# A change to a kernel

A Trainium2 kernel in raw Bass. Each change is traced through the code before it is run; then its result is given, and at the end why.

## The inputs

From the reference program:

~~~python
kernel_name = 'mk_seq_preln_d4_jaxref_r8_ba65c3'
~~~

The reference program's inputs, by name, type and shape:

~~~text
L0_attn_query: float32 [8, 512, 128]
L0_attn_Wq: float32 [128, 128]
L0_attn_bq: float32 [128]
L0_attn_Wk: float32 [128, 128]
L0_attn_bk: float32 [128]
L0_attn_Wv: float32 [128, 128]
L0_attn_bv: float32 [128]
L0_attn_Wo: float32 [128, 128]
L0_attn_bo: float32 [128]
L0_attn_temperature: float32 []
L0_attn_landmark_idx: int32 [64]
L0_ffn_w_gate_w: float32 [128, 8]
L0_ffn_w_gate_b: float32 [8]
L0_ffn_W1: float32 [8, 128, 32]
L0_ffn_b1: float32 [8, 32]
L0_ffn_W2: float32 [8, 32, 128]
L0_ffn_b2: float32 [8, 128]
L1_attn_w_qkv: float32 [128, 192]
L1_attn_w_o: float32 [128, 128]
L1_ffn_Ws1: float32 [128, 512]
L1_ffn_bs1: float32 [512]
L1_ffn_Ws2: float32 [256, 128]
L1_ffn_bs2: float32 [128]
L1_ffn_We1: float32 [12, 128, 768]
L1_ffn_be1: float32 [12, 768]
L1_ffn_We2: float32 [12, 384, 128]
L1_ffn_be2: float32 [12, 128]
L1_ffn_Wr: float32 [128, 12]
L1_ffn_br: float32 [12]
L2_attn_W_in: float32 [128, 384]
L2_attn_W_ctrl: float32 [128, 136]
L2_attn_b_ctrl: float32 [136]
L2_attn_w_q: float32 [128, 1, 4]
L2_attn_w_k: float32 [128, 1, 4]
L2_attn_w_v: float32 [128, 1, 4]
L2_attn_W_out: float32 [128, 128]
L2_attn_b_out: float32 [128]
L2_attn_ramp_logit: float32 [128]
L2_ffn_router_w: float32 [8, 128]
L2_ffn_wg: float32 [8, 128, 512]
L2_ffn_wu: float32 [8, 128, 512]
L2_ffn_wd: float32 [8, 512, 128]
L3_attn_Wqkv: float32 [128, 384]
L3_attn_Wout: float32 [128, 128]
L3_ffn_router_weight: float32 [8, 128]
L3_ffn_router_bias: float32 [8]
L3_ffn_gate_up_proj: float32 [8, 512, 128]
L3_ffn_gate_up_proj_bias: float32 [8, 512]
L3_ffn_down_proj: float32 [8, 128, 256]
L3_ffn_down_proj_bias: float32 [8, 128]
~~~

## The kernel

This version passes the check below. Parts that the changes do not touch are left out, as marked.

~~~python
from contextlib import ExitStack
import numpy as np
import concourse.bass as bass
from concourse import mybir
F32 = mybir.dt.float32
I32 = mybir.dt.int32
U32 = mybir.dt.uint32
BF16 = mybir.dt.bfloat16
ALU = mybir.AluOpType
ACT = mybir.ActivationFunctionType
AX = mybir.AxisListType
P = 128
D = 128
BATCH, SEQ = 8, 512
N = BATCH * SEQ
TILES = N // P
BLK = 512
NBLK = N // BLK
TPB = BLK // P
# ... lines 20 to 22 left out
class Core:
    def __init__(self, nc, ctx):
        self.nc, self.ctx, self.sems = nc, ctx, []
        self.x = self.sb("x", [P, TILES, D])
        self.xT = self.sb("xT", [P, N])
        self.ident = self.sb("ident", [P, P])
# ... lines 29 to 32 left out
        self.table_filled = nc.alloc_semaphore("table_filled")
    def sb(self, name, shape, dt=F32, ctx=None):
        return (ctx or self.ctx).enter_context(self.nc.sbuf_tensor(name, shape, dt))
    def ps(self, name, shape, dt=F32, ctx=None):
        return (ctx or self.ctx).enter_context(self.nc.psum_tensor(name, shape, dt))
    def sem(self, name):
        s = self.nc.alloc_semaphore(name)
        self.sems.append(s)
        return s
# ... lines 42 to 45 left out
    def dram(self, name, shape, dt=F32):
        return self.nc.dram_tensor(name, shape, dt, kind="Internal").ap()
def start(core, x_in):
    nc = core.nc
    loaded, filled, zeroed = core.sem("x_loaded"), core.sem("ident_filled"), core.sem("zeroed")
    with nc.Block() as block:
        @block.sync
        def _(sp):
            sp.dma_start(core.x[:, :, :], x_in.rearrange("(t p) d -> p t d", p=P)).then_inc(loaded, 16)
            sp.wait_ge(zeroed, 1)
            sp.dma_start(core.table_x[0:1, :], core.zeros[0:1, 0:D]).then_inc(core.table_filled, 16)
            sp.dma_start(core.table_y[0:1, :], core.zeros[0:1, 0:D]).then_inc(core.table_filled, 16)
            sp.dma_start(core.table_x[1:TABLE_ROWS, :].rearrange("(p n k) d -> p n (k d)", p=P, k=4),
                         core.zeros[:, :].rearrange("p (o k) -> p o k", o=1)
                         .to_broadcast([P, (TABLE_ROWS - 1) // P // 4, 4 * D])).then_inc(core.table_filled, 16)
            sp.wait_ge(loaded, 16)
        @block.gpsimd
        def _(pool):
            pool.memset(core.zeros[:, :], 0.0).then_inc(zeroed, 1)
            pool.memset(core.ident[:, :], 0.0).then_inc(filled, 1)
            pool.memset(core.neghalf[:, :], -0.5)
# ... lines 67 to 81 stand in the diff
    xn_ready, turned = core.sem(name + "_xn_ready"), core.sem(name + "_turned")
    copied = core.sem(name + "_copied")
    with ExitStack() as ctx:
        if combined is not None:
            slots, weights, table_rows = combined
            fetched = [core.sem(f"{name}_fetched{b}") for b in range(NBLK)]
# ... lines 88 to 91 left out
        ring = 2 if xn_all is None else NBLK
        xn = core.sb(name + "_xn", [P, 2, TPB, D], ctx=ctx) if xn_all is None \
            else xn_all[:, :, :].rearrange("p (b t) d -> p b t d", t=TPB)
        turn = core.ps(name + "_turn", [P, 2, BLK], ctx=ctx)
        block = ctx.enter_context(nc.Block())
# ... lines 97 to 140 left out
        def _(pe):
            for b in range(NBLK):
                pe.wait_ge(xn_ready, b + 1)
                if b >= 2:
                    pe.wait_ge(copied, b - 1)
                for t in range(TPB):
                    last = pe.transpose(turn[:, b % 2, t * P:(t + 1) * P], xn[:, b % ring, t, :], core.ident[:, :])
                last.then_inc(turned, 1)
        @block.scalar
        def _(act):
# ... lines 151 to 154 left out
            for b in range(NBLK):
# ... lines 156 to 158 left out
                for t in range(TPB):
                    last = act.activation(xn[:, b % ring, t, :], core.x[:, TPB * b + t, :], ACT.Identity,
                                          scale=rstd[:, b % 2, t:t + 1], bias=shift[:, b % 2, t:t + 1])
# ... lines 162 to 165 left out
def add_back(core, name, yT):
    nc = core.nc
    turned, added = core.sem(name + "_turned"), core.sem(name + "_added")
    with ExitStack() as ctx:
        turn = core.ps(name + "_turn", [P, 4, TPB, P], ctx=ctx)
        block = ctx.enter_context(nc.Block())
        @block.tensor
        def _(pe):
            for b in range(NBLK):
                if b >= 4:
                    pe.wait_ge(added, b - 3)
                for t in range(TPB):
                    c = b * BLK + t * P
                    last = pe.transpose(turn[:, b % 4, t, :], yT[:, c:c + P], core.ident[:, :])
                last.then_inc(turned, 1)
        @block.vector
        def _(dve):
            for b in range(NBLK):
                dve.wait_ge(turned, b + 1)
                xb = core.x[:, b * TPB:(b + 1) * TPB, :]
                dve.tensor_tensor(xb, xb, turn[:, b % 4, :, :], ALU.add).then_inc(added, 1)
def route(core, name, w_in, b_in, wts, E, K, mode, tau=1.0):
    nc = core.nc
    loaded, logits_ready, biased = core.sem(name + "_loaded"), core.sem(name + "_logits"), core.sem(name + "_biased")
    turned, const_ready = core.sem(name + "_turned"), core.sem(name + "_const")
    shifted, exped = core.sem(name + "_shifted"), core.sem(name + "_exped")
    with ExitStack() as ctx:
        sb = lambda n, s, dt=F32: core.sb(name + "_" + n, s, dt, ctx)
# ... lines 194 to 200 left out
        ps_t = core.ps(name + "_ps_t", [P, 512], ctx=ctx)
        block = ctx.enter_context(nc.Block())
# ... lines 203 to 205 left out
        def _(sp):
            sp.dma_start(w_sb[:, :], w_in).then_inc(loaded, 16)
            if b_in is not None:
                sp.dma_start(b_sb[0:E, :], b_in).then_inc(loaded, 16)
        @block.gpsimd
        def _(pool):
            for e in range(E):
                last = pool.memset(rev[:, e:e + 1], float(E - e))
            last.then_inc(const_ready, 1)
# ... lines 215 to 228 left out
        def _(act):
            act.wait_ge(shifted, 1)
            act.activation(probs[:, :, :], shift[:, :, :], ACT.Exp, scale=1.0 / tau).then_inc(exped, 1)
# ... lines 232 to 298 left out
def keep_best(core, name, wts, keep, group_in, before_in, bits_in, per_batch, times_weight):
    nc = core.nc
    E, HALF, TOP = 8, 2, 32
    ncol = HALF if per_batch else 1
    loaded, turned, rows_ready = core.sem(name + "_loaded"), core.sem(name + "_turned"), core.sem(name + "_rows")
    counted, summed = core.sem(name + "_counted"), core.sem(name + "_summed")
    tallied, spread = core.sem(name + "_tallied"), core.sem(name + "_spread")
    chosen, back = core.sem(name + "_chosen"), core.sem(name + "_back")
    with ExitStack() as ctx:
        sb = lambda n, s, dt=F32: core.sb(name + "_" + n, s, dt, ctx)
        group, before = sb("group", [P, P]), sb("before", [P, P])
        bits = sb("bits", [P, TOP], I32)
        rows, gt, eq, incl = (sb(n, [P, HALF, P]) for n in ("rows", "gt", "eq", "incl"))
# ... lines 312 to 323 left out
        block = ctx.enter_context(nc.Block())
        @block.sync
        def _(sp):
            sp.dma_start(group[:, :], group_in).then_inc(loaded, 16)
            sp.dma_start(before[:, :], before_in).then_inc(loaded, 16)
            sp.dma_start(bits[:, :], bits_in).then_inc(loaded, 16)
# ... lines 330 to 353 left out
        def _(dve):
# ... lines 355 to 360 left out
            def next_bit(i):
# ... lines 362 to 367 left out
                dve.wait_ge(summed, i + 1)
# ... lines 369 to 404 left out
def weight_rows(core, name, wts, E, rows_sb, rows_dram):
    nc = core.nc
    turned, copied, saved = core.sem(name + "_turned"), core.sem(name + "_copied"), core.sem(name + "_saved")
    with ExitStack() as ctx:
        turn = core.ps(name + "_turn", [P, 4, BLK], ctx=ctx)
        block = ctx.enter_context(nc.Block())
        @block.tensor
        def _(pe):
            for b in range(NBLK):
                if b >= 4:
                    pe.wait_ge(copied, b - 3)
                for t in range(TPB):
                    last = pe.transpose(turn[0:E, b % 4, t * P:(t + 1) * P], wts[:, b * TPB + t, :], core.ident[:, :])
                last.then_inc(turned, 1)
        @block.vector
        def _(dve):
            for b in range(NBLK):
                dve.wait_ge(turned, b + 1)
                dve.tensor_copy(rows_sb[0:E, b * BLK:(b + 1) * BLK], turn[0:E, b % 4, :]).then_inc(copied, 1)
        @block.sync
        def _(sp):
            if rows_dram is not None:
# ... lines 427 to 573 stand in the diff
    loaded, up_ready, gelu_done = core.sem(name + "_loaded"), core.sem(name + "_up_ready"), core.sem(name + "_gelu_done")
    act_done, y_ready, added = core.sem(name + "_act_done"), core.sem(name + "_y_ready"), core.sem(name + "_added")
    with ExitStack() as ctx:
        sb = lambda n, s, dt=F32: core.sb(name + "_" + n, s, dt, ctx)
        w1, w2, b1, b2 = sb("w1", [P, C, P]), sb("w2", [P, C, D]), sb("b1", [P, C]), sb("b2", [E, D])
        spread = sb("spread", [P, C, N])
        gelu, act_out = sb("gelu", [P, C, 2, BLK]), sb("act", [P, C, 2, BLK])
        ps_h = core.ps(name + "_ps_h", [P, C, 2, BLK], ctx=ctx)
        ps_y = core.ps(name + "_ps_y", [P, 2, TPB, D], ctx=ctx)
        block = ctx.enter_context(nc.Block())
        @block.sync
        def _(sp):
            sp.dma_start(w1[:, :, :], w1_in).then_inc(loaded, 16)
            sp.dma_start(w2[:, :, :], w2_in).then_inc(loaded, 16)
            sp.dma_start(b1[:, :], b1_in).then_inc(loaded, 16)
            sp.dma_start(b2[:, :], b2_in).then_inc(loaded, 16)
            for e in range(E):
                at = SUB * (e % 4)
                sp.dma_start(spread[at:at + SUB, e // 4, :], rows_dram[e:e + 1, :].to_broadcast([SUB, N]))\
                    .then_inc(loaded, 16)
        ALL = 16 * (4 + E)
        @block.tensor
        def _(pe):
            pe.wait_ge(loaded, ALL)
            def down(b):
                pe.wait_ge(act_done, C * (b + 1))
                if b >= 2:
                    pe.wait_ge(added, b - 1)
                for t in range(TPB):
                    cut = slice(t * P, (t + 1) * P)
                    for c in range(C):
                        pe.matmul(ps_y[:, b % 2, t, :], act_out[:, c, b % 2, cut], w2[:, c, :],
# ... lines 606 to 608 left out
                last.then_inc(y_ready, 1)
# ... lines 610 to 619 left out
        def _(act):
            for b in range(NBLK):
                for c in range(C):
                    act.wait_ge(up_ready, C * b + c + 1)
                    if b >= 2:
                        act.wait_ge(act_done, C * (b - 2) + c + 1)
                    act.activation(gelu[:, c, b % 2, :], ps_h[:, c, b % 2, :], ACT.Gelu, bias=b1[:, c:c + 1])\
                       .then_inc(gelu_done, 1)
        @block.vector
        def _(dve):
            dve.wait_ge(loaded, ALL)
            def add(b):
                dve.wait_ge(y_ready, b + 1)
                xb = core.x[:, b * TPB:(b + 1) * TPB, :]
                dve.tensor_tensor(xb, xb, ps_y[:, b % 2, :, :], ALU.add).then_inc(added, 1)
            for b in range(NBLK):
                for c in range(C):
                    dve.wait_ge(gelu_done, C * b + c + 1)
                    if b >= 2:
                        dve.wait_ge(y_ready, b - 1)
# ... lines 640 to 644 left out
def layer0_ffn(core, A):
    layernorm(core, "l0f_ln")
    with ExitStack() as ctx:
        wts = core.sb("l0f_wts", [P, TILES, 8], ctx=ctx)
        rows = core.sb("l0f_rows", [P, N], ctx=ctx)
        rows_dram = core.dram("l0f_rows_dram", [8, N])
# ... lines 651 to 654 left out
HEADS, HD = 16, 8
# ... lines 656 to 659 left out
def rope_attention(core, name, wqkv_in, wo_in, tables_in, masks_in, identb_in):
    nc = core.nc
    G, KV, PARTS = HEADS // 4, 4, 3
# ... lines 663 to 666 left out
    S = {n: core.sem(f"{name}_{n}") for n in (
        "loaded", "const_ready", "x_var", "xn_ready", "rotated", "split", "scores", "exp_done", "pv_done", "o_copied",
        "work_ready", "work_taken")}
    stacked = [core.sem(f"{name}_stacked{i}") for i in range(2)]
    WORK = {}
    ORDER = {}
# ... lines 673 to 677 left out
        for at in sorted(ORDER[s]):
            WORK[ORDER[s][at]] = len(WORK)
    with ExitStack() as ctx:
        sb = lambda n, s, dt=F32: core.sb(name + "_" + n, s, dt, ctx)
# ... lines 682 to 700 left out
        block = ctx.enter_context(nc.Block())
        live = lambda b: 0 <= b < BATCH
        unit = lambda b, g, u: (b * G + g) * 5 + u
        rows = lambda par, n: slice(64 * par, 64 * par + n)
        steps = range(-3, BATCH + 1)
        turned = ps_w[:, :, :].rearrange("p a c -> p (a c)").bitcast(BF16)
# ... lines 707 to 1034 left out
def alibi_attention(core, name, table_rows, wqkv_in, wo_in, q_rows_in, k_rows_in, masks_in, identb_in):
    nc = core.nc
    G, PAIRS = HEADS // 4, HEADS // 2
    PARTS = 3
    SCALE = float(1.0 / np.sqrt(np.float32(HD)))
    S = {n: core.sem(f"{name}_{n}") for n in (
        "loaded", "const_ready", "combined", "x_var", "xn_ready", "q_split", "k_split", "first_scores", "max_taken", "half_max", "max_split",
        "scores", "exp_done", "pv_done", "o_copied", "work_ready", "work_taken")}
# ... lines 1043 to 1046 left out
    WORK, ORDER = {}, {}
# ... lines 1048 to 1052 left out
        for at in sorted(ORDER[s]):
            WORK[ORDER[s][at]] = len(WORK)
    with ExitStack() as ctx:
        sb = lambda n, s, dt=F32: core.sb(name + "_" + n, s, dt, ctx)
# ... lines 1057 to 1075 left out
        block = ctx.enter_context(nc.Block())
        live = lambda b: 0 <= b < BATCH
        unit = lambda b, g, u: (b * G + g) * 5 + u
        rows = lambda par, n: slice(64 * par, 64 * par + n)
# ... lines 1080 to 1453 left out
LAND, REG = 64, 1e-6
COLS = LAND + HD + 1
# ... lines 1456 to 1459 left out
    S = {n: core.sem(f"{name}_{n}") for n in (
        "loaded", "const_ready", "onehot_ready", "seq_done", "xb_ready", "qkv_ready", "parts_ready", "turned", "copied",
        "gathered", "land_ready", "w_ready", "w_clamped", "w_exped", "w_full", "dist_ready", "clamped", "phi_ready",
        "z_ready", "z_taken", "z_turned", "z_full", "saved")}
    with ExitStack() as ctx:
        sb = lambda n, s, dt=F32: core.sb(name + "_" + n, s, dt, ctx)
        wqkv, bias = sb("wqkv", [P, 3 * D]), sb("bias", [P, 3 * D])
        identb = sb("identb", [P, P], BF16)
        regeye = sb("regeye", [LAND, LAND])
        temp, scale = sb("temp", [P, 1]), sb("scale", [P, 1])
# ... lines 1470 to 1472 left out
        xb = sb("xb", [P, BLK])
# ... lines 1474 to 1487 left out
        ps = core.ps(name + "_ps", [P, 8, 512], ctx=ctx)
        block = ctx.enter_context(nc.Block())
# ... lines 1490 to 1705 left out
def solve(core, name, w_dram, z_dram, y_dram):
    nc = core.nc
    OWN = 60
# ... lines 1709 to 1712 left out
        sb = lambda n, s, dt=F32: core.sb(name + "_" + n, s, dt, ctx)
        m, rinv = sb("m", [P, LAND, COLS]), sb("rinv", [P, LAND])
        y = sb("y", [P, LAND, HD + 1])
        scaled = sb("scaled", [P, OWN, COLS - OWN])
# ... lines 1717 to 1719 left out
        block = ctx.enter_context(nc.Block())
# ... lines 1721 to 1724 left out
        def _(sp):
            sp.dma_start(m[:, :, 0:LAND], w_dram).then_inc(loaded, 16)
            sp.dma_start(m[:, :, LAND:COLS], z_dram.rearrange("b a h k c -> (b a h) k c")).then_inc(loaded, 16)
            sp.wait_ge(solved, 1)
            sp.dma_start(y_dram.rearrange("b a h k c -> (b a h) k c"), y[:, :, :]).then_inc(saved, 16)
            sp.wait_ge(saved, 16)
# ... lines 1731 to 1792 left out
    S = {n: core.sem(f"{name}_{n}") for n in (
        "loaded", "const_ready", "y_loaded0", "y_loaded1", "land_ready", "dist_ready", "clamped", "phi_ready", "used",
        "o_copied", "o_turned", "o_normed", "a_turned", "a_copied", "y_ready", "x_added")}
    with ExitStack() as ctx:
        sb = lambda n, s, dt=F32: core.sb(name + "_" + n, s, dt, ctx)
        wo, bo, ones = sb("wo", [P, D]), sb("bo", [1, D]), sb("ones", [1, P])
        temp, scale = sb("temp", [P, 1]), sb("scale", [P, 1])
# ... lines 1800 to 1806 left out
        ps_t = core.ps(name + "_ps_t", [P, 2, 512], ctx=ctx)
        ps_m = core.ps(name + "_ps_m", [P, 512], ctx=ctx)
        block = ctx.enter_context(nc.Block())
# ... lines 1810 to 1843 left out
        def _(pool):
            pool.memset(y2[:, :, :, :], 0.0)
            pool.memset(ones[:, :], 1.0)
            pool.drain()
            pool.sem_inc(S["const_ready"], 1)
# ... lines 1849 to 1955 left out
RHEADS, RD, CHUNK = 4, 32, 32
# ... lines 1957 to 1959 left out
    S = {n: core.sem(f"{name}_{n}") for n in (
        "loaded", "const_ready", "taps_ready", "seq_done", "conv_ready", "ctrl_ready", "silu_done", "square_done", "gates_done",
        "spread_ready", "ss_ready", "norm_ready", "recip_ready", "r_turned", "r_copied", "expanded", "kdiag_ready",
        "prod_ready", "l_ready", "all_read", "l_saved", "qkv_read", "spread_taken")}
    with ExitStack() as ctx:
        sb = lambda n, s, dt=F32: core.sb(name + "_" + n, s, dt, ctx)
# ... lines 1966 to 1977 left out
        ps = core.ps(name + "_ps", [P, 8, 512], ctx=ctx)
        block = ctx.enter_context(nc.Block())
# ... lines 1980 to 1998 left out
        def _(pool):
            pool.memset(kdiag[:, :, :], 0.0)
            pool.drain()
            pool.sem_inc(S["const_ready"], 1)
# ... lines 2003 to 2135 left out
    loaded, started, done, saved = (core.sem(f"{name}_{n}") for n in ("loaded", "started", "done", "saved"))
    with ExitStack() as ctx:
        sb = lambda n, s, dt=F32: core.sb(name + "_" + n, s, dt, ctx)
# ... lines 2139 to 2141 left out
        block = ctx.enter_context(nc.Block())
# ... lines 2143 to 2155 left out
        def _(sp):
            sp.dma_start(l_sb[:, :, :, :], l_dram.rearrange("b h (g c) s t -> (b h g) c s t", c=SYS)).then_inc(loaded, 16)
            sp.wait_ge(done, 2)
            sp.dma_start(t_dram.rearrange("b h (g c) s t -> (b h g) c s t", c=SYS), t_sb[:, :, :, :]).then_inc(saved, 16)
            sp.wait_ge(saved, 16)
        @block.gpsimd
        def _(pool):
            pool.memset(t_sb[:, :, :, :], 0.0)
            pool.drain()
            pool.memset(t_sb[:, :, :, :].rearrange("p c s t -> p c (s t)")[:, :, 0:CHUNK * CHUNK:CHUNK + 1], 1.0)
            pool.drain()
            pool.sem_inc(started, 1)
            pool.wait_ge(loaded, 16)
            rows_off(pool, MINE, 1, lambda n, size: outer_p[:, :, 0:size])
        @block.vector
        def _(dve):
            dve.wait_ge(started, 1)
            dve.wait_ge(loaded, 16)
            rows_off(dve, 0, MINE, lambda n, size: outer[:, :].rearrange("p (s k) -> p s k", s=MINE)[:, :, 0:size])
# ... lines 2175 to 2177 left out
    S = {n: core.sem(f"{name}_{n}") for n in (
        "loaded", "const_ready", "operands", "step_done", "s_ready", "so_ready", "x_ready", "o1_done", "u_ready", "u_diag_a", "u_diag_v",
        "c_ready", "s_turned", "s_diag_a", "s_diag_v")}
    with ExitStack() as ctx:
        sb = lambda n, s, dt=F32: core.sb(name + "_" + n, s, dt, ctx)
# ... lines 2183 to 2185 left out
        state, turned = sb("state", [P, BATCH, RD]), sb("turned", [P, BATCH, RD])
        sdiag, udiag = sb("sdiag", [P, BATCH, P]), sb("udiag", [P, BATCH, P])
        xT, xtok, o1 = sb("xT", [P, BATCH, RD]), sb("xtok", [P, BATCH, RD]), sb("o1", [P, BATCH, RD])
        ps_a = core.ps(name + "_ps_a", [P, 2, 512], ctx=ctx)
        ps_u = core.ps(name + "_ps_u", [P, 2, 512], ctx=ctx)
        ps_c = core.ps(name + "_ps_c", [P, 2, 512], ctx=ctx)
        block = ctx.enter_context(nc.Block())
# ... lines 2193 to 2199 left out
        def _(sp):
            load(sp, (0, 1))
        @block.gpsimd
        def _(pool):
            pool.memset(sdiag[:, :, :], 0.0)
            pool.memset(udiag[:, :, :], 0.0)
            pool.memset(tdiag[:, :, :, :], 0.0)
            pool.memset(state[:, :, :], 0.0)
            pool.drain()
            pool.sem_inc(S["const_ready"], 1)
# ... lines 2210 to 2333 left out
    S = {n: core.sem(f"{name}_{n}") for n in (
        "loaded", "ramp_exp", "squared", "ss_ready", "root_ready", "recip_ready", "r_turned", "r_copied", "expanded",
        "o_normed", "y_ready", "gated", "turned")}
    with ExitStack() as ctx:
        sb = lambda n, s, dt=F32: core.sb(name + "_" + n, s, dt, ctx)
# ... lines 2339 to 2343 left out
        ps = core.ps(name + "_ps", [P, 4, 512], ctx=ctx)
        block = ctx.enter_context(nc.Block())
        @block.sync
        def _(sp):
            for dst, src in ((w_out[:, :], A["L2_w_out"]), (b_out[:, :], A["L2_b_out"]), (ramp[:, :], A["L2_ramp"]),
                             (ones4[:, :], A["c_ones4"]), (pick[:, :, :], A["c_pick_o"])):
                sp.dma_start(dst, src).then_inc(S["loaded"], 16)
# ... lines 2351 to 2414 left out
                dve.tensor_tensor(y[:, :], y[:, :], og[:, bass.ds(b * SEQ, SEQ)], ALU.mult).then_inc(S["gated"], 1)
# ... lines 2416 to 2431 left out
        self.last = core.sb("l2a_last", [P, CHUNKS, BATCH], ctx=ctx)
# ... lines 2433 to 2445 left out
def place_tokens(core, name, wts, E, span, slots, weights, skip, blk_row=None):
    nc = core.nc
    COLS = TILES * E
    NB = (TABLE_ROWS - 1) // span
    made, masked, summed = core.sem(name + "_made"), core.sem(name + "_masked"), core.sem(name + "_summed")
    with ExitStack() as ctx:
        sb = lambda n, s, dt=F32: core.sb(name + "_" + n, s, dt, ctx)
# ... lines 2453 to 2478 left out
        def _(pe):
            pe.wait_ge(made, 1)
            pe.wait_ge(masked, 1)
            pe.matmul(ps_b[:, 0:COLS], before[:, :], flat(mask), start=True, stop=True)
            pe.matmul(ps_t[:, 0:COLS], ones[:, :], flat(mask), start=True, stop=True).then_inc(summed, 1)
# ... lines 2484 to 2554 left out
        def _(pool):
            scatter_tokens(core, pool, xn, skip, scattered)
def shared_expert(core, name, rows, w1_in, b1_in, w2_in, b2_in, xn, skip):
    nc = core.nc
    E, C = b2_in.shape[0], 2
# ... lines 2560 to 2571 left out
        def _(sp):
            sp.dma_start(w1[:, :, :], w1_in[0]).then_inc(loaded, 16)
            sp.dma_start(w2[:, :, :], w2_in[0]).then_inc(loaded, 16)
            sp.dma_start(b1[:, :], b1_in[0]).then_inc(loaded, 16)
            sp.dma_start(b2[:, :], b2_in).then_inc(loaded, 16)
        @block.gpsimd
        def _(pool):
            scatter_tokens(core, pool, xn, skip, scattered)
# ... lines 2580 to 2605 left out
        def _(act):
            act.wait_ge(loaded, 64)
            for s in range(C * NBLK):
                act.wait_ge(gu_ready, s + 1)
                if s >= 2:
                    act.wait_ge(act_done, s - 1)
                act.activation(gelu[:, s % 2, :], ps_g[:, s % 2, :], ACT.Gelu, bias=b1[:, s % C:s % C + 1])\
                   .then_inc(gelu_done, 1)
# ... lines 2614 to 2616 left out
            def add(b):
                dve.wait_ge(y_ready, b + 1)
                xb = core.x[:, b * TPB:(b + 1) * TPB, :]
                dve.tensor_tensor(xb, xb, ps_y[:, b % 2, :, :], ALU.add).then_inc(added, 1)
# ... lines 2621 to 2632 left out
def slot_ffn(core, name, rounds, sizes, C, func, w_in, w_cols, blk_row=None):
    nc = core.nc
    gathered = blk_row is not None
    U = len(sizes)
    BPW = 1 if gathered else 2
    NW = U // BPW
    MAXT, FROM = max(sizes), [sum(sizes[:k]) * P for k in range(U)]
# ... lines 2640 to 2646 left out
    with ExitStack() as ctx:
# ... lines 2648 to 2651 left out
        gate, act_out = sb("gate", [P, 2, MAXT * P]), sb("act", [P, U, C, MAXT * P])
        y_sb = sb("y", [P, U, MAXT, D])
        ps_t, ps_g, ps_u, ps_y = (core.ps(f"{name}_ps_{n}", [P, 2, BLK], ctx=ctx) for n in ("t", "g", "u", "y"))
        block = ctx.enter_context(nc.Block())
        w1 = lambda k, c: w[:, k // BPW, c * P:(c + 1) * P]
        w2 = lambda k, c: w[:, k // BPW, (2 * C + c) * P:(2 * C + c + 1) * P]
        b1 = lambda k, c: w[:, k // BPW, 3 * C * P + c:3 * C * P + c + 1] if gathered else 0.0
# ... lines 2659 to 2667 left out
        def _(sp):
# ... lines 2669 to 2672 left out
            def store(r, k):
                sp.wait_ge(y_copied, r * U + (k + 1))
                sp.dma_start(slots_of(core.table_y, r, k), y_sb[:, k, 0:sizes[k], :]).then_inc(y_stored[k], 16)
# ... lines 2676 to 2706 left out
        def _(pe):
            def turn(r, k, first):
                pe.wait_ge(x_loaded[k], r * 16 + 16)
                if not (first and k < 2):
                    pe.wait_ge(copied, r * U + (k - 1))
                for t in range(sizes[k]):
                    last = pe.transpose(ps_t[:, k % 2, t * P:(t + 1) * P], xs[:, k, t, :], core.ident[:, :])
                last.then_inc(turned, 1)
            def up(r, k, first):
# ... lines 2716 to 2726 left out
            def down(r, k, first):
                pe.wait_ge(act_done, r * (U * C) + (k + 1) * C)
                if not (first and k < 2):
                    pe.wait_ge(y_copied, r * U + (k - 1))
                for t in range(sizes[k]):
                    for c in range(C):
                        last = pe.matmul(ps_y[:, k % 2, t * P:(t + 1) * P], act_out[:, k, c, t * P:(t + 1) * P],
                                         w2(k, c), start=(c == 0), stop=(c == C - 1))
                last.then_inc(y_ready, 1)
# ... lines 2736 to 2786 left out
        def _(dve):
            def products(r, k, first):
                n = sizes[k] * P
                for c in range(C):
                    q = (k * C + c) % 2
                    dve.wait_ge(gate_done, r * (U * C) + (k * C + c + 1))
                    if c == 0 and gathered:
                        dve.wait_ge(w_loaded[k], r * 16 + 16)
                    if c == 0 and not first:
                        dve.wait_ge(y_ready, r * U + (k + 1 - U))
                    if gathered:
                        dve.scalar_tensor_tensor(out=act_out[:, k, c, 0:n], in0=ps_u[:, q, 0:n],
                                                 scalar=b1(k, C + c), in1=gate[:, q, 0:n],
                                                 op0=ALU.add, op1=ALU.mult).then_inc(act_done, 1)
                    else:
                        dve.tensor_tensor(act_out[:, k, c, 0:n], ps_u[:, q, 0:n], gate[:, q, 0:n], ALU.mult)\
                           .then_inc(act_done, 1)
            def copy_out(r, k, first):
                n = sizes[k] * P
                dve.wait_ge(y_ready, r * U + (k + 1))
# ... lines 2807 to 2810 left out
            for k in range(U):
                dve.sem_inc(y_stored[k], 16)
# ... lines 2813 to 2823 left out
            copy_out(rounds - 1, U - 1, False)
def layer2_ffn(core, A):
# ... lines 2826 to 2835 left out
def layer1_ffn(core, A):
    NB = (TABLE_ROWS - 1) // 256
    with ExitStack() as ctx:
# ... lines 2839 to 2842 left out
        blk_row = core.sb("l1f_blk_row", [P, NB], U32, ctx)
        rows = core.sb("l1f_rows", [P, N], ctx=ctx)
        layernorm(core, "l1f_ln", xn)
        route(core, "l1f_route", A["L1_router_w"], A["L1_router_b"], wts, 12, 2, "topk", 1.5)
        place_tokens(core, "l1f_place", wts, 12, 256, slots, weights, skip, blk_row)
        weight_rows(core, "l1f_wr", wts, 13, rows, None)
# ... lines 2849 to 2855 stand in the diff
        rows = core.sb("l3f_rows", [P, N], ctx=ctx)
# ... lines 2857 to 2864 stand in the diff
    def w1(w):
        e, d, f = w.shape
        return c(w.reshape(e, d, f // P, P))
    def w2(w):
        e, f, d = w.shape
        return c(w.reshape(e, f // P, P, d).transpose(0, 2, 1, 3))
    def cols(b):
        e, f = b.shape
        return c(b.reshape(e, f // P, P).transpose(0, 2, 1))
# ... lines 2874 to 2886 left out
    masks = np.stack([np.where(later, -1e30, 0), np.where(later.T, -1e30, 0), np.eye(P)]).astype(bf16)
    half = HD // 2
    inv_freq = np.float32(1.0) / np.float32(10000.0) ** (np.arange(half, dtype=np.float32) / np.float32(half))
    angle = np.arange(SEQ, dtype=np.float32)[:, None] * inv_freq[None, :]
    by_tile = lambda a: a.reshape(TPB, P, half).transpose(1, 0, 2)
# ... lines 2892 to 2932 left out
    return {
# ... lines 2934 to 2943 left out
        "L0_wqkv": c(np.concatenate([g["L0_attn_Wq"].T, g["L0_attn_Wk"].T, g["L0_attn_Wv"].T], 1)),
        "L0_bqkv": np.concatenate([g["L0_attn_bq"], g["L0_attn_bk"], g["L0_attn_bv"]]).reshape(1, 3 * D),
        "L0_temp": g["L0_attn_temperature"].reshape(1, 1), "L0_idx": g["L0_attn_landmark_idx"].reshape(1, LAND),
        "L0_wo": c(g["L0_attn_Wo"].T), "L0_bo": g["L0_attn_bo"].reshape(1, D),
# ... lines 2948 to 2950 left out
        "x_in": c(g["L0_attn_query"].reshape(N, D)),
# ... lines 2952 to 2957 left out
        "L0_w1": c(g["L0_ffn_W1"].transpose(1, 0, 2).reshape(D, 2, P)), "L0_b1": c(g["L0_ffn_b1"].reshape(2, P).T),
        "L0_w2": c(g["L0_ffn_W2"].reshape(2, P, D).transpose(1, 0, 2)), "L0_b2": g["L0_ffn_b2"],
        "L1_router_w": g["L1_ffn_Wr"], "L1_router_b": g["L1_ffn_br"].reshape(-1, 1),
        "L1_ws1": w1(gate_first(g["L1_ffn_Ws1"][None])), "L1_ws2": w2(g["L1_ffn_Ws2"][None]),
        "L1_bs1": cols(gate_first(g["L1_ffn_bs1"][None])),
        "L1_w": by_row(w1(gate_first(g["L1_ffn_We1"])), w2(g["L1_ffn_We2"]), cols(gate_first(g["L1_ffn_be1"]))),
        "L1_b2": np.concatenate([g["L1_ffn_be2"], g["L1_ffn_bs2"].reshape(1, D)]),
        "L2_router_w": c(g["L2_ffn_router_w"].T),
# ... lines 2966 to 2982 stand in the diff
    arrays = packed(inputs)
    nc = _bacc.Bacc("TRN2", target_bir_lowering=False, num_devices=1)
    A = {k: nc.dram_tensor(k, a.shape, mybir.dt.from_np(a.dtype), kind="ExternalInput").ap()
         for k, a in arrays.items()}
    x_out = nc.dram_tensor("x_out", [N, D], F32, kind="ExternalOutput").ap()
    forward(nc, A, x_out)
    r = _run(nc, [arrays], core_ids=[0])
    return r.results[0]["x_out"].reshape(BATCH, SEQ, D)
~~~

## The check

Each version is built for the chip and then run in the instruction-level simulator with its race detector on. The run must end, and the outputs must be finite and agree with the reference within bounds. A version can fail by a data race, a semaphore race, a deadlock, NaN or inf, wrong values, a read of memory that it has not written, or a refusal by the build. The simulator fills memory that was never written with NaN and refuses most reads of bytes that still belong to an earlier tile.

## Change 1, to the kernel above

~~~diff
--- before.py
+++ after.py
@@ -67,15 +67,6 @@
             pool.wait_ge(filled, 1)
             pool.affine_select(out=core.ident[:, :], in_=core.ident[:, :], compare_op=ALU.not_equal, fill=1.0,
                                base=0, pattern=[[-1, P]], channel_multiplier=1)
-def store(core, x_out):
-    nc = core.nc
-    stored = core.sem("x_stored")
-    with nc.Block() as block:
-        @block.sync
-        def _(sp):
-            sp.dma_start(x_out.rearrange("(t p) d -> p t d", p=P), core.x[:, :, :]).then_inc(stored, 16)
-            sp.wait_ge(stored, 16)
-            sp.wait_ge(core.table_filled, 48)
 def layernorm(core, name, xn_all=None, combined=None):
     nc = core.nc
     var_ready, rstd_ready = core.sem(name + "_var_ready"), core.sem(name + "_rstd_ready")
@@ -427,147 +418,164 @@
                 sp.wait_ge(copied, NBLK)
                 sp.dma_start(rows_dram, rows_sb[0:E, :]).then_inc(saved, 16)
                 sp.wait_ge(saved, 16)
-def expert_ffn(core, name, yT, w1_in, w2_in, b1_in, b2_in, rows_dram, E, C):
+def expert_ffn(core, name, w1_in, w2_in, b1_in, b2_in, rows_dram, E, C, x_out):
     nc = core.nc
-    PAR = 2
-    ROUNDS = E // PAR
-    STEPS = NBLK * C
-    w_ready = [core.sem(f"{name}_w_ready{k}") for k in range(PAR)]
-    wb_ready = [core.sem(f"{name}_wb_ready{k}") for k in range(PAR)]
-    gu_ready, gate_done = core.sem(name + "_gu_ready"), core.sem(name + "_gate_done")
-    act_done, down_done = core.sem(name + "_act_done"), core.sem(name + "_down_done")
-    y_done, added = core.sem(name + "_y_done"), core.sem(name + "_added")
-    pre_done, half_done = core.sem(name + "_pre_done"), core.sem(name + "_half_done")
-    LAG = 2
-    CREDIT = 2
+    STEPS = E * NBLK * C
+    LAG, RING = 3, 4
+    S = {n: core.sem(f"{name}_{n}") for n in (
+        "b_loaded", "b_ready", "g_ready", "u_ready", "g_taken", "u_taken", "clipped", "gated", "scaled", "act_done",
+        "y_ready", "y_taken", "summed", "turned", "added", "stored")}
+    w_ready = [core.sem(f"{name}_w_ready{e}") for e in range(E)]
+    wb_ready = [core.sem(f"{name}_wb_ready{k}") for k in range(2)]
     with ExitStack() as ctx:
         sb = lambda n, s, dt=F32: core.sb(name + "_" + n, s, dt, ctx)
-        w1, w2 = sb("w1", [P, PAR, 2 * C, P]), sb("w2", [P, PAR, C, P])
-        b1, b2 = sb("b1", [P, PAR, 2 * C]), sb("b2", [P, PAR])
-        wb = sb("wb", [P, PAR, N])
-        gate, act_out = sb("gate", [P, 2, BLK]), sb("act", [P, 2, BLK])
-        g_sb, up, half = (sb(n, [P, 2, BLK]) for n in ("g", "up", "half"))
-        y_sb = sb("y", [P, 2, BLK])
-        ps_g = core.ps(name + "_ps_g", [P, 2, BLK], ctx=ctx)
-        ps_u = core.ps(name + "_ps_u", [P, 2, BLK], ctx=ctx)
-        ps_y = core.ps(name + "_ps_y", [P, 2, BLK], ctx=ctx)
+        w1, w2 = sb("w1", [P, E, 2 * C, P]), sb("w2", [P, E, C, P])
+        b1, b2 = sb("b1", [P, E, 2 * C]), sb("b2", [P, E])
+        wb = sb("wb", [P, 2, N])
+        gate, up, sig, act_out = (sb(n, [P, RING, BLK]) for n in ("gate", "up", "sig", "act"))
+        y, yT = sb("y", [P, BLK]), sb("yT", [P, N])
+        ps_g, ps_u, ps_y, ps_t = (core.ps(f"{name}_ps_{n}", [P, 2, BLK], ctx=ctx) for n in "guyt")
         block = ctx.enter_context(nc.Block())
-        loads = 4
-        def rounds(eng):
-            return eng.Fori(0, ROUNDS)
+        split = lambda s: (s // (NBLK * C), s // C % NBLK, s % C)
         @block.sync
         def _(sp):
-            with rounds(sp) as r:
-                for k in range(PAR):
-                    e = r * PAR + k
-                    sp.wait_ge(y_done, (r * PAR + k - PAR + 1) * NBLK + PAR * NBLK)
-                    sp.dma_start(w1[:, k, :, :], w1_in[bass.ds(e, 1)].rearrange("o p c f -> p (o c) f"))\
-                        .then_inc(w_ready[k], 16)
-                    sp.dma_start(w2[:, k, :, :], w2_in[bass.ds(e, 1)].rearrange("o p c f -> p (o c) f"))\
-                        .then_inc(w_ready[k], 16)
-                    sp.dma_start(b1[:, k, :], b1_in[bass.ds(e, 1)].rearrange("o p c -> p (o c)"))\
-                        .then_inc(w_ready[k], 16)
-                    sp.dma_start(b2[:, k:k + 1], b2_in[bass.ds(e, 1)].rearrange("o p c -> p (o c)"))\
-                        .then_inc(w_ready[k], 16)
-                    sp.dma_start(wb[:, k, :], rows_dram[bass.ds(e, 1), :].to_broadcast([P, N]))\
-                        .then_inc(wb_ready[k], 16)
+            sp.dma_start(w1[:, 0, :, :], w1_in[0]).then_inc(w_ready[0], 16)
+            sp.dma_start(b1[:, :, :], b1_in).then_inc(S["b_loaded"], 16)
+            sp.dma_start(w2[:, 0, :, :], w2_in[0]).then_inc(w_ready[0], 16)
+            sp.dma_start(b2[:, :], b2_in).then_inc(S["b_loaded"], 16)
+            for e in range(E):
+                if e >= 2:
+                    sp.wait_ge(S["y_taken"], (e - 1) * NBLK)
+                sp.dma_start(wb[:, e % 2, :], rows_dram[e:e + 1, :].to_broadcast([P, N])).then_inc(wb_ready[e % 2], 16)
+                if e + 1 < E:
+                    sp.dma_start(w1[:, e + 1, :, :], w1_in[e + 1]).then_inc(w_ready[e + 1], 16)
+                    sp.dma_start(w2[:, e + 1, :, :], w2_in[e + 1]).then_inc(w_ready[e + 1], 16)
+            for b in range(NBLK):
+                sp.wait_ge(S["added"], b + 1)
+                sp.dma_start(x_out[b * BLK:(b + 1) * BLK, :].rearrange("(t p) d -> p t d", p=P),
+                             core.x[:, b * TPB:(b + 1) * TPB, :]).then_inc(S["stored"], 16)
+            sp.wait_ge(S["stored"], 16 * NBLK)
+            sp.wait_ge(core.table_filled, 48)
         @block.tensor
         def _(pe):
-            with rounds(pe) as r:
-                base = r * (PAR * STEPS)
-                def down(s):
-                    k, c = s // STEPS, s % C
-                    u = s // C
-                    pe.wait_ge(act_done, base + s + 1 + CREDIT)
-                    if c == 0:
-                        pe.wait_ge(y_done, r * (PAR * NBLK) + (u - 1 + PAR * NBLK))
-                    pe.matmul(ps_y[:, u % 2, :], w2[:, k, c, :], act_out[:, s % 2, :],
-                              start=(c == 0), stop=(c == C - 1)).then_inc(down_done, 1)
-                for s in range(PAR * STEPS):
-                    k, b, c = s // STEPS, s // C % NBLK, s % C
-                    if s % STEPS == 0:
-                        pe.wait_ge(w_ready[k], (r + 1) * (16 * loads))
-                    pe.wait_ge(pre_done, base + s - 1 + CREDIT)
-                    xb = core.xT[:, b * BLK:(b + 1) * BLK]
-                    pe.matmul(ps_g[:, s % 2, :], w1[:, k, c, :], xb, start=True, stop=True)
-                    pe.matmul(ps_u[:, s % 2, :], w1[:, k, C + c, :], xb, start=True, stop=True)\
-                        .then_inc(gu_ready, 1)
-                    if s >= LAG:
-                        down(s - LAG)
-                for s in range(PAR * STEPS - LAG, PAR * STEPS):
-                    down(s)
+            def gate_up(s):
+                e, b, c = split(s)
+                if s % (NBLK * C) == 0:
+                    pe.wait_ge(w_ready[e], 32)
+                xb = core.xT[:, b * BLK:(b + 1) * BLK]
+                if s >= 2:
+                    pe.wait_ge(S["g_taken"], s - 1)
+                pe.matmul(ps_g[:, s % 2, :], w1[:, e, c, :], xb, start=True, stop=True).then_inc(S["g_ready"], 1)
+                if s >= 2:
+                    pe.wait_ge(S["u_taken"], s - 1)
+                pe.matmul(ps_u[:, s % 2, :], w1[:, e, C + c, :], xb, start=True, stop=True).then_inc(S["u_ready"], 1)
+            def down(s):
+                e, b, c = split(s)
+                u = s // C
+                pe.wait_ge(S["act_done"], s + 1)
+                if c == 0 and u >= 2:
+                    pe.wait_ge(S["y_taken"], u - 1)
+                last = pe.matmul(ps_y[:, u % 2, :], w2[:, e, c, :], act_out[:, s % RING, :],
+                                 start=(c == 0), stop=(c == C - 1))
+                if c == C - 1:
+                    last.then_inc(S["y_ready"], 1)
+            def turn(b):
+                pe.wait_ge(S["summed"], (E - 1) * NBLK + b + 1)
+                if b >= 2:
+                    pe.wait_ge(S["added"], b - 1)
+                for t in range(TPB):
+                    at = b * BLK + t * P
+                    last = pe.transpose(ps_t[:, b % 2, t * P:(t + 1) * P], yT[:, at:at + P], core.ident[:, :])
+                last.then_inc(S["turned"], 1)
+            for s in range(STEPS + LAG):
+                if s < STEPS:
+                    gate_up(s)
+                if s >= LAG:
+                    down(s - LAG)
+                done = (s - LAG) // C - (E - 1) * NBLK - 2
+                if (s - LAG) % C == C - 1 and done >= 0:
+                    turn(done)
+            turn(NBLK - 2)
+            turn(NBLK - 1)
         @block.scalar
         def _(act):
-            with rounds(act) as r:
-                base = r * (PAR * STEPS)
-                for s in range(PAR * STEPS):
-                    k, c = s // STEPS, s % C
-                    act.wait_ge(pre_done, base + s + 1 + CREDIT)
-                    act.wait_ge(act_done, base + s - 1 + CREDIT)
-                    act.activation(gate[:, s % 2, :], g_sb[:, s % 2, :], ACT.Sigmoid, scale=1.702)\
-                       .then_inc(gate_done, 1)
+            act.wait_ge(S["b_ready"], 1)
+            for s in range(STEPS):
+                e, b, c = split(s)
+                act.wait_ge(S["u_ready"], s + 1)
+                if s >= RING:
+                    act.wait_ge(S["scaled"], s - RING + 1)
+                act.activation(up[:, s % RING, :], ps_u[:, s % 2, :], ACT.Identity, bias=b1[:, e, C + c:C + c + 1])\
+                   .then_inc(S["u_taken"], 1)
+                act.wait_ge(S["g_taken"], s + 1)
+                if s >= RING:
+                    act.wait_ge(S["act_done"], s - RING + 1)
+                act.activation(sig[:, s % RING, :], gate[:, s % RING, :], ACT.Sigmoid, scale=1.702)\
+                   .then_inc(S["gated"], 1)
         @block.vector
         def _(dve):
-            dve.sem_inc(act_done, CREDIT)
-            dve.sem_inc(pre_done, CREDIT)
-            dve.sem_inc(gate_done, CREDIT)
-            dve.sem_inc(y_done, PAR * NBLK)
-            with rounds(dve) as r:
-                base = r * (PAR * STEPS)
-                def finish(u):
-                    k, b = u // NBLK, u % NBLK
-                    dve.wait_ge(down_done, base + (u + 1) * C)
-                    dve.wait_ge(added, r * (PAR * NBLK) + u - 1 + CREDIT)
-                    if b == 0:
-                        dve.wait_ge(wb_ready[k], r * 16 + 16)
-                    dve.scalar_tensor_tensor(out=y_sb[:, u % 2, :], in0=ps_y[:, u % 2, :], scalar=b2[:, k:k + 1],
-                                             in1=wb[:, k, b * BLK:(b + 1) * BLK], op0=ALU.add, op1=ALU.mult)\
-                       .then_inc(y_done, 1)
-                for s in range(PAR * STEPS):
-                    k, c = s // STEPS, s % C
-                    if s % STEPS == 0:
-                        dve.wait_ge(w_ready[k], (r + 1) * (16 * loads))
-                    if s % STEPS == 0:
-                        dve.tensor_scalar(b1[:, k, C:2 * C], b1[:, k, C:2 * C], 1.0, None, ALU.add)
-                        dve.drain()
-                    dve.wait_ge(gate_done, base + s - 1 + CREDIT)
-                    dve.wait_ge(gu_ready, base + s + 1)
-                    dve.tensor_scalar(g_sb[:, s % 2, :], ps_g[:, s % 2, :], b1[:, k, c:c + 1], 7.0,
-                                      ALU.add, ALU.min)
-                    dve.tensor_scalar(up[:, s % 2, :], ps_u[:, s % 2, :], b1[:, k, C + c:C + c + 1], 8.0,
-                                      ALU.add, ALU.min).then_inc(pre_done, 1)
-                    dve.drain()
-                    dve.wait_ge(act_done, base + s - 1 + CREDIT)
-                    dve.scalar_tensor_tensor(out=half[:, s % 2, :], in0=up[:, s % 2, :], scalar=-6.0,
-                                             in1=g_sb[:, s % 2, :], op0=ALU.max, op1=ALU.mult)\
-                       .then_inc(half_done, 1)
-                    if s >= C + LAG - 1 and (s - LAG + 1) % C == 0:
-                        finish((s - LAG + 1) // C - 1)
-                for u in range((PAR * STEPS - LAG) // C, PAR * NBLK):
-                    finish(u)
+            dve.wait_ge(S["b_loaded"], 32)
+            dve.tensor_scalar(b1[:, :, C:2 * C], b1[:, :, C:2 * C], 1.0, None, ALU.add).then_inc(S["b_ready"], 1)
+            def take_gate(s):
+                e, b, c = split(s)
+                dve.wait_ge(S["g_ready"], s + 1)
+                if s >= RING:
+                    dve.wait_ge(S["gated"], s - RING + 1)
+                dve.tensor_scalar(gate[:, s % RING, :], ps_g[:, s % 2, :], b1[:, e, c:c + 1], 7.0, ALU.add, ALU.min)\
+                   .then_inc(S["g_taken"], 1)
+            def scale(s):
+                dve.wait_ge(S["clipped"], s + 1)
+                if s >= RING:
+                    dve.wait_ge(S["act_done"], s - RING + 1)
+                dve.tensor_tensor(act_out[:, s % RING, :], up[:, s % RING, :], gate[:, s % RING, :], ALU.mult)\
+                   .then_inc(S["scaled"], 1)
+            def weigh(u):
+                e, b = u // NBLK, u % NBLK
+                dve.wait_ge(S["y_ready"], u + 1)
+                if b == 0:
+                    dve.wait_ge(wb_ready[e % 2], 16 * (e // 2 + 1))
+                yb = yT[:, b * BLK:(b + 1) * BLK]
+                dve.scalar_tensor_tensor(out=yb if e == 0 else y[:, :], in0=ps_y[:, u % 2, :], scalar=b2[:, e:e + 1],
+                                         in1=wb[:, e % 2, b * BLK:(b + 1) * BLK], op0=ALU.add, op1=ALU.mult)\
+                   .then_inc(S["y_taken"], 1)
+                dve.drain()
+                if e:
+                    dve.tensor_tensor(yb, yb, y[:, :], ALU.add).then_inc(S["summed"], 1)
+                else:
+                    dve.sem_inc(S["summed"], 1)
+            def add(b):
+                dve.wait_ge(S["turned"], b + 1)
+                xb = core.x[:, b * TPB:(b + 1) * TPB, :]
+                dve.tensor_tensor(xb, xb, ps_t[:, b % 2, :].rearrange("p (t d) -> p t d", t=TPB), ALU.add)\
+                   .then_inc(S["added"], 1)
+            for s in range(STEPS + LAG + 1):
+                if s < STEPS:
+                    take_gate(s)
+                if 1 <= s <= STEPS:
+                    scale(s - 1)
+                u = (s - LAG - 1) // C
+                if (s - LAG - 1) % C == C - 1 and u >= 0:
+                    weigh(u)
+                    if u - (E - 1) * NBLK - 3 >= 0:
+                        add(u - (E - 1) * NBLK - 3)
+            for b in range(NBLK - 3, NBLK):
+                add(b)
         @block.gpsimd
         def _(pool):
-            pool.memset(yT[:, :], 0.0)
-            pool.drain()
-            pool.sem_inc(added, CREDIT)
-            with rounds(pool) as r:
-                base = r * (PAR * STEPS)
-                def add(u):
-                    b = u % NBLK
-                    pool.wait_ge(y_done, r * (PAR * NBLK) + (u + 1 + PAR * NBLK))
-                    yb = yT[:, b * BLK:(b + 1) * BLK]
-                    pool.tensor_tensor(yb, yb, y_sb[:, u % 2, :], ALU.add).then_inc(added, 1)
-                for s in range(PAR * STEPS):
-                    pool.wait_ge(gate_done, base + s + 1 + CREDIT)
-                    pool.wait_ge(half_done, base + s + 1)
-                    if s >= 2:
-                        pool.wait_ge(down_done, base + s - 1)
-                    pool.tensor_tensor(act_out[:, s % 2, :], half[:, s % 2, :], gate[:, s % 2, :], ALU.mult)\
-                        .then_inc(act_done, 1)
-                    if s >= C + LAG and (s - LAG) % C == 0:
-                        add((s - LAG) // C - 1)
-                for u in range((PAR * STEPS - 1 - LAG) // C, PAR * NBLK):
-                    add(u)
+            def clip(s):
+                pool.wait_ge(S["u_taken"], s + 1)
+                pool.tensor_scalar(up[:, s % RING, :], up[:, s % RING, :], 8.0, -6.0, ALU.min, ALU.max)\
+                    .then_inc(S["clipped"], 1)
+            def multiply(s):
+                pool.wait_ge(S["scaled"], s + 1)
+                pool.wait_ge(S["gated"], s + 1)
+                pool.tensor_tensor(act_out[:, s % RING, :], act_out[:, s % RING, :], sig[:, s % RING, :], ALU.mult)\
+                    .then_inc(S["act_done"], 1)
+            for s in range(STEPS + 1):
+                if s < STEPS:
+                    clip(s)
+                if s:
+                    multiply(s - 1)
 def masked_ffn(core, name, rows, rows_dram, w1_in, b1_in, w2_in, b2_in):
     nc = core.nc
     E, C, SUB = 8, 2, 32
@@ -2849,7 +2857,7 @@
         shared_expert(core, "l1fs", rows, A["L1_ws1"], A["L1_bs1"], A["L1_ws2"], A["L1_b2"], xn, skip)
         slot_ffn(core, "l1f", NB // 4, [2, 2, 2, 2], 3, ACT.Gelu, A["L1_w"], 9 * P + 6, blk_row)
         layernorm(core, "l2a_ln", combined=(slots, weights, TABLE_ROWS))
-def layer3_ffn(core, A):
+def layer3_ffn(core, A, x_out):
     layernorm(core, "l3f_ln")
     with ExitStack() as ctx:
         wts = core.sb("l3f_wts", [P, TILES, 8], ctx=ctx)
@@ -2857,8 +2865,7 @@
         rows_dram = core.dram("l3f_rows_dram", [8, N])
         route(core, "l3f_route", A["L3_router_w"], A["L3_router_b"], wts, 8, 4, "topk")
         weight_rows(core, "l3f_wr", wts, 8, rows, rows_dram)
-        expert_ffn(core, "l3f", rows, A["L3_w1"], A["L3_w2"], A["L3_b1"], A["L3_b2"], rows_dram, 8, 2)
-        add_back(core, "l3f_add", rows)
+        expert_ffn(core, "l3f", A["L3_w1"], A["L3_w2"], A["L3_b1"], A["L3_b2"], rows_dram, 8, 2, x_out)
 def packed(inputs):
     g = {k: np.asarray(v) for k, v in inputs.items()}
     c = np.ascontiguousarray
@@ -2966,17 +2973,17 @@
         "L2_w": by_row(w1(np.concatenate([g["L2_ffn_wg"], g["L2_ffn_wu"]], 2)), w2(g["L2_ffn_wd"])),
         "L3_router_w": c(g["L3_ffn_router_weight"].T), "L3_router_b": g["L3_ffn_router_bias"].reshape(-1, 1),
         "L3_w1": w1(g["L3_ffn_gate_up_proj"].transpose(0, 2, 1)), "L3_w2": w2(g["L3_ffn_down_proj"].transpose(0, 2, 1)),
-        "L3_b1": cols(g["L3_ffn_gate_up_proj_bias"]), "L3_b2": c(g["L3_ffn_down_proj_bias"][:, :, None]),
+        "L3_b1": c(cols(g["L3_ffn_gate_up_proj_bias"]).transpose(1, 0, 2)), "L3_b2": c(g["L3_ffn_down_proj_bias"].T),
     }
 def forward(nc, A, x_out):
     with ExitStack() as ctx:
         core = Core(nc, ctx)
         start(core, A["x_in"])
         for layer in (layer0_attention, layer0_ffn, layer1_attention, layer1_ffn,
-                      layer2_attention, layer2_ffn, layer3_attention, layer3_ffn):
+                      layer2_attention, layer2_ffn, layer3_attention):
             layer(core, A)
             core.free_sems()
-        store(core, x_out)
+        layer3_ffn(core, A, x_out)
 def kernel(**inputs):
     import concourse.bacc as _bacc
     from concourse.bass_utils import run_bass_kernel_spmd as _run
~~~

### Trace

1. Diff, in order.
 - `store` goes: semaphore `x_stored`, the output DMA and the wait on `table_filled`.
 - `expert_ffn` is rewritten: resident `w1`, `w2`, `b1`, `b2`; `wb` with 2 slots; rings of 4 in `gate`, `up`, `sig`, `act_out`; one `y`; its own `yT`; PSUM `ps_g`, `ps_u`, `ps_y`, `ps_t`; 26 semaphores. It now turns `yT`, adds into `core.x` and stores.
 - `layer3_ffn` takes `x_out` and drops `add_back`.
 - `packed` changes the layouts of `L3_b1` and `L3_b2`.
 - `forward` calls `layer3_ffn` last.

2. Removed store. The new sync program waits `S["added"] >= b+1` before storing block b, then `stored >= 128` and `table_filled >= 48`. `add(b)` raises `added` on the write of `core.x`. Eight blocks of 512 rows cover N = 4096, so all output is written.

3. Shapes. `cols` gives [8,128,4]; the transpose (1,0,2) gives [128,8,4], which fits `b1` [P,E,2C] with C = 2. The down bias transposed is [128,8], fitting `b2`. `w1_in[e]` is [128,4,128] and `w2_in[e]` is [128,2,128]; both fit their slots. Indices c and C+c keep gate and up apart as before.

4. Space. The new SBUF tensors take w1 16, w2 8, wb 32, the rings 32, y 2 and yT 16 KiB, about 106 KiB. With x, xT and rows at 16 KiB each this is far below the roughly 208 KiB usable. PSUM takes 4 tensors × 2 banks = 8 banks, exactly full, the same count as `slot_ffn`. GpSimd touches only `up`, `act_out` and `sig`, all SBUF.

5. Loads. `w_ready[e]` gets two increments of 16 and PE waits for 32. `b_loaded` is waited at its full total. For `wb`, e=2 waits `y_taken >= 8`, so experts 0 and its eight reads are finished before slot 0 is rewritten; e=7 waits 48, covering expert 5. The shared `wb_ready[e % 2]` never has two loads in flight, since the earlier one was waited for by `weigh`.

6. PSUM reuse. `gate_up(2)` waits `g_taken >= 1` and `u_taken >= 1`, the readers of bank 0. `down` with u=2 waits `y_taken >= 1`. `turn(2)` waits `added >= 1`. Each is the exact earlier reader.

7. Does `scale(s)` overwrite `act_out[:, s % 4, :]` while `down(s-4)` reads it? It waits only on `act_done >= s-3`, the Pool write. At s=4 it sits in DVE iteration 5, after `take_gate(5)` waited `g_ready >= 6`. PE issued `down(0)` in its iteration 3, before `gate_up(5)`, and the Trainium skill (TensorE page) says matmuls complete in program order. At s=127, `take_gate(127)` waited for `gate_up(127)`, issued after `down(123)`. Closed by `g_ready`.

8. `up` and `sig`. ACT writes `up` slot s%4 after `scaled >= s-3`, so its last reader is done; Pool clips after `u_taken`. `sig` is rewritten after `act_done >= s-3`, so `multiply(s-4)` has read it. Both hold.

9. Who orders the write of `gate[:, s % 4, :]` before each reader? ACT has `act.wait_ge(S["g_taken"], s + 1)`. The other reader is `scale(s)` on DVE: `dve.tensor_tensor(act_out..., up..., gate[:, s % RING, :], ALU.mult)`. Its waits are `clipped >= s+1` and, from s=4, `act_done >= s-3`. DVE issues `take_gate(0)`, `take_gate(1)`, `scale(0)`.

10. Does `clipped >= 1` imply `take_gate(0)` finished? `clip(0)` waits `u_taken >= 1`, raised by the up activation of step 0. ACT waits `g_taken >= 1` only after that activation, so the chain does not pass through the gate write. `take_gate(1)` waits `g_ready >= 2`, but `gate_up(1)` waits on no `g_taken`, as s < 2. No link exists at s=0.

11. Later trips: at s=6, `take_gate(7)` waits for `gate_up(7)`, which needed `g_taken >= 6`, that is `take_gate(5)`, one short of `take_gate(6)`. The `dve.drain()` in `weigh` falls in odd iterations from 5, so it follows `take_gate(7)` but not `take_gate(6)` before `scale(6)`. Every even s is uncovered; odd s from 5 is closed by the drain.

12. What orders it on the chip? The Trainium skill (VectorE page) says DVE's per-op DRAIN does not make a same-engine read-after-write safe, and that a semaphore or one intervening DVE op removed the stale read in measurement. One op, `take_gate(1)`, does intervene, so silicon would probably read right values. That is an observed spacing, with no wait or explicit drain behind it; a detector built on waits would see an unordered pair.

13. `y` and `yT`. `weigh` writes `y`, drains, then adds: read-after-write closed. The next `weigh` rewrites `y` two iterations later behind four DVE ops, a write after read on the same engine with no covering wait or drain between. `yb` from the previous expert has eight `weigh` drains between. `summed` mixes `sem_inc` after a drain for e=0 with attached increments; `turn` waits from 57 up, beyond the first eight.

14. Deadlock check. PE turns 0..5 in the loop (s=130 gives u=63, done=5), then 6 and 7. DVE adds 0..4 in the loop (s=131 gives 63-59=4), then 5, 6, 7. `turn(6)` needs `added >= 5`, met by `add(4)`. `turn(0)` at PE iteration 120 needs `weigh(56)` from DVE iteration 117. `down(2)` and its successors need `scale` one DVE iteration after the gate. No cycle appears.

15. Weighing: values, counts, shapes and banks hold. The main exposed place is `gate` written by `take_gate(s)` and read by `scale(s)` on the same engine with neither semaphore nor drain, first at s=0 and at every even s. The forecast is a reported data race there. The remaining doubt is whether the detector accepts queue order with an op between.

Verdict before the run: it fails with a data race (chance of passing: 36 in 100).

### Result

The version failed with a data race.

~~~text
RaceCondition: Single-core race (core 0)
READ(l3f_gate) without proper synchronization with prior op WRITE(l3f_gate) which is DVE instruction #4329, but this READ is only synchronized with DVE instructions through #4328.
Prior Instruction I-22966 : DVE TensorScalarPtr wait:S[l3f_g_ready]>=1 out=[dt.float32@l3f_gate_set:[[2048, 128], [1, 512]]] in=[dt.float32@l3f_ps_g_set:[[1024, 128], [1, 512]], dt.float32@l3f_b1_set:[[32, 128], [1, 1]], 7] op0=AluOpType.add reverse0=False op1=AluOpType.min reverse1=False apply_transpose=False is_tensor_scalar_addr=False is_scalar_tensor_tensor=False is_tensor_tensor_scan=False negate_second_output=False  update:S[l3f_g_taken]++1
Current Instruction I-22970 : DVE TensorTensor wait:S[l3f_clipped]>=1 out=[dt.float32@l3f_act_set:[[2048, 128], [1, 512]]] in=[dt.float32@l3f_up_set:[[2048, 128], [1, 512]], dt.float32@l3f_gate_set:[[2048, 128], [1, 512]]] op=AluOpType.mult  update:S[l3f_scaled]++1
~~~

## Trying a fix

Step 15, from steps 9 to 11, found it: DVE write #4329 is `take_gate(0)`; the `scale(0)` read is covered only through #4328, with `l3f_clipped` no help. `scale(s)` must wait for `g_taken`. The rewrite of `y` in `weigh` gets a wait on `summed` as a precaution.

~~~diff
--- before.py
+++ after.py
@@ -525,4 +525,5 @@
                    .then_inc(S["g_taken"], 1)
             def scale(s):
+                dve.wait_ge(S["g_taken"], s + 1)
                 dve.wait_ge(S["clipped"], s + 1)
                 if s >= RING:
@@ -532,4 +533,6 @@
             def weigh(u):
                 e, b = u // NBLK, u % NBLK
+                if u:
+                    dve.wait_ge(S["summed"], u)
                 dve.wait_ge(S["y_ready"], u + 1)
                 if b == 0:
~~~

`g_taken >= s + 1` counts exactly `take_gate(0)` to `take_gate(s)`, all issued earlier on DVE, so every `scale(s)` is ordered without a new cycle. `summed >= u` likewise counts only earlier `weigh` calls, and covers the last rewrites of `y`. No increment or byte is added. The remaining risk is a fault hidden behind step 0, such as the `act_out` reuse, which rests on PE order through `g_ready`. Chance of passing: 87 in 100.

The patched version passed the check.

The run confirms that the `g_taken` wait cures the fault and that no race hidden behind it remains for the check; the patched version was not run on a chip. It gives up any start of `scale(s)` before `take_gate(s)` completes. No run tested the `summed` hunk alone, so its need is unproven: the `g_taken` wait already orders the rewrites of `y` through `weigh(61)`, leaving only `weigh(62)` and `weigh(63)`.

## Why change 1 failed

The rule for the race detector, borne out by the message, is that a same-engine read-after-write on DVE needs a completed wait or an explicit drain; queue order does not supply it, and the Trainium skill (VectorE page) says DVE's per-op DRAIN does not make it safe. Before the change, `dve.drain()` stood between the write of `g_sb` and its read.

On a chip this is likely harmless: another DVE op stands between write and read at every uncovered s, and the skill page measured that one intervening op removes the stale read. That is a measurement, not a guarantee; not run here.

The trace in hindsight. The forecast of a data race was right. Steps 9 and 10 decided it and hold. Step 7's "It waits only on `act_done >= s-3`" leaves out `clipped >= s+1`, which step 9 names; that wait also comes after `gate_up(s)`, and so after `down(s-4)`, and the step's conclusion stands. Step 11's drain clause holds when "before `scale(6)`" is read with `take_gate(6)` alone: the drain of iteration 7 follows `scale(6)`, and that of iteration 5 precedes `take_gate(6)`. Step 15's "first at s=0 and at every even s" leaves out s=1 and s=3, which come before the first useful drain. The result settles step 15's doubt: the detector does not accept queue order with an op between. Step 13's "behind four DVE ops" does not hold at the end: only `add(2)` and `scale(127)` stand between `weigh(61)` and `weigh(62)`, and only `add(3)` between `weigh(62)` and `weigh(63)`. Its suspicion on `y` is closed in the patched version; whether it would fail alone was not run.

To carry over. When a rewrite drops a `drain` or splits a DVE write from its later DVE read, follow each semaphore that the reader, or a DVE op before it, waits on back to its source. Check that a chain passes through that write or a later DVE op, or that an explicit drain stands between the two, starting with the first trip.
